# A change to a kernel

A Trainium2 kernel in raw Bass. Each change is traced through the code before it is run; then its result is given, and at the end why.

## The inputs

From the reference program:

~~~python
kernel_name = 'mk_rec_standalone_d1_rec_r8_85f9b7'
~~~

The reference program's inputs, by name, type and shape:

~~~text
r_sequence_ids: int32 [2048, 200]
r_retrieved_indices: int32 [2048, 50]
L0_rec_item_embeddings: float32 [12500, 512]
L0_rec_W_rec: float32 [512, 512]
L0_rec_b_rec: float32 [512]
L0_rec_gate_W: float32 [512, 1024]
L0_rec_gate_b: float32 [512]
L0_rec_proj_W: float32 [12500, 512]
L0_rec_proj_b: float32 [12500]
~~~

## The kernel

This version passes the check below. Parts that the changes do not touch are left out, as marked.

~~~python
import itertools
from collections import deque
from contextlib import ExitStack
import concourse.bass as bass
from concourse import mybir
F32 = mybir.dt.float32
F16 = mybir.dt.float16
BF16 = mybir.dt.bfloat16
I32 = mybir.dt.int32
I16 = mybir.dt.int16
U8 = mybir.dt.uint8
ALU = mybir.AluOpType
ACT = mybir.ActivationFunctionType
AX = mybir.AxisListType
P = 128
G = 512
KH = 4
H = 512
QUAD = 4
UNIT = 8
RING = 6
STAGE = 3
CVT = 3
SLOT = 2
GROUPS = 7
LANES = 2
LANE = 4
# ... lines 28 to 30 left out
ROWS = 4
ROW_SLOTS = 3
BANKS = 5
COUNT_BANKS = 3
# ... lines 35 to 53 left out
}
WEIGHTS = dict(sum=1, high=(3, 3, 4), low=(3, 3, 4))
STRIPS = dict(square=(34, 36), sum=(36, 38), high=(38, 41), low=(41, 44))
# ... lines 57 to 62 stand in the diff
        self.users, self.items, self.hidden = users, items, hidden
        self.low_seq = seq_len - P
        self.chunks = -(-items // P)
        self.pairs = self.chunks // 2
        self.groups = users // G
        self.blocks = users // P
        self.quads = G // QUAD
        self.units = G // UNIT
        self.width = next(n for n in range(512, 0, -1) if items % n == 0)
        self.strips = items // self.width
# ... lines 73 to 78 left out
    def quads_by(self, i, half=1):
# ... lines 80 to 82 left out
    def place_batches(self):
# ... lines 84 to 93 left out
        done = 0
        for batch in self.batches:
            while not free:
# ... lines 97 to 108 left out
                if r == self.rounds - 1:
                    late.append((done + 2, (self.group_of[b, 0], ("ret", b))))
                done += 1
# ... lines 112 to 115 left out
        assert self.mid_until > 0
def pooling_program(nc, pl, ids, ret_ids, emb, w_rec_t, b_rec, w_gate_t, b_gate, proj_t, proj_b,
                    emb_parts, pool_dram, ret_dram, out):
    NQ, NP, NG, NB, K = pl.chunks, pl.pairs, pl.groups, pl.blocks, pl.top_k
# ... lines 120 to 130 stand in the diff
        return 1 + max(n for n, step in enumerate(STEPS) if step[0] <= t)
    strip_steps = {"square": {9: 2}, "sum": {10: 2}, "high": {12: 2}, "low": {12: 2}}
    for t in range(3, TURNS):
        if t < NS:
            strip_steps["square"][begun(t - 1)] = t
            strip_steps["sum"][begun(t - 1) + 2] = t
        wide = len(LOADS[t - 1][1]) > 1
# ... lines 138 to 140 left out
    with ExitStack() as scope:
        def sem(name):
            return scope.enter_context(nc.semaphore(name))
        def sb(name, shape, dt):
            return scope.enter_context(nc.sbuf_tensor(name, shape, dt))
        counts = sb("counts", [P, 2 * NQ * G], U8)
        ring = sb("ring", [P, RING * 2 * 2 * H], F16)
        mid = sb("mid", [P, STAGE * 4096 + CVT * 2048], U8)
        keys = sb("keys", [P, 12288 + 2 * 8 * NQ * 2 * 2], U8)
        row_hots_t = sb("row_hots", [P, 2 * 8 * P * 2], F16)
        gathered = sb("gathered", [P, GROUPS * SLOT, H], F32)
# ... lines 152 to 165 left out
        fused_unscale = sb("fused_unscale", [P, NG], F32)
        weight_sq = sb("weight_sq", [P, 4], F32)
        strip_sq = sb("strip_sq", [P, NS], F32)
        strip_scale = sb("strip_scale", [P, NS], F32)
        strip_unscale = sb("strip_unscale", [P, NS], F32)
        out_scale = sb("out_scale", [P, 2, 2], F32)
        def part_of(tile, at, bytes_, dt):
            return tile[:, at:at + bytes_].bitcast(dt)
# ... lines 174 to 191 left out
        side = 2 * NQ * G // 2
# ... lines 193 to 224 left out
        SW = KH * W
# ... lines 226 to 230 left out
        bias_at = parts_at + 2 * 2 * SW * 2
        bias = part_of(counts, bias_at, 2 * W * 4, F32).rearrange("p (s w) -> p s w", s=2)
        strip_pairs = -(-(2 * SW * 4) // (2 * G))
        bias_pairs = -(-(bias_at + 2 * W * 4 - side) // (2 * G))
        slots_at = bias_at + 2 * W * 4
        slots_at += -slots_at % 64
        slots = [gathered[:, SLOT * a:SLOT * (a + 1)] for a in range(GROUPS)]
        slots.append(part_of(mid, 8192, 4096, F32).rearrange("p (a h) -> p a h", a=SLOT))
        slots += [part_of(counts, slots_at + 4096 * a, 4096, F32).rearrange("p (a h) -> p a h", a=SLOT) for a in range(3)]
        assert slots_at + 3 * 4096 <= 2 * NQ * G
        rows = ring[:, 0:ROW_SLOTS * ROWS * W * 2].bitcast(F32).rearrange("p (s v w) -> p s v w", s=ROW_SLOTS, v=ROWS)
# ... lines 242 to 247 stand in the diff
        dense_ps = [count_ps[:, 1], count_ps[:, 2]]
        def logit_bank(n):
# ... lines 250 to 287 left out
        raw_in = sem("raw_in")
        dense_made = sem("dense_made")
        dense_moved = sem("dense_moved")
# ... lines 291 to 308 left out
        fused_low = sem("fused_low")
# ... lines 310 to 313 left out
        strip_scaled = sem("strip_scaled")
        strip_high = sem("strip_high")
        strip_low = sem("strip_low")
# ... lines 317 to 323 stand in the diff
                eng.wait_ge(pooled_done, KH * (g + 1))
            else:
                eng.wait_ge(pair_pooled, g * (NP - 1) + i + 1)
# ... lines 327 to 355 left out
        def adds_in_last(i):
            first, last = ADDS_PASS[NG - 2:NG]
            return first + (last - first) * pass_work[i] // pass_work[-1]
        def adds_by_block(n):
            first, last = ADDS_PASS[NG - 1], len(pl.adds)
# ... lines 361 to 363 left out
        proj = proj_t.rearrange("(k p) i -> p k i", p=P)
        block0 = scope.enter_context(nc.Block())
        @block0.sync
        def _(sp):
            def load_ids(g):
                if g > 0:
                    sp.wait_ge(ids_ready, g)
                sp.dma_start(raw, ids[:, g]).then_inc(ids_in, 16)
            def load_stage(i):
                sp.dma_start(staged(i), table[:, 2 * i:2 * i + 2]).then_inc(staged_in(i)[0], 16)
            def store_parts(i):
                sp.wait_ge(low_made, i + 1)
                sp.dma_start(parts[:, 2 * i:2 * i + 2], ring_v[:, i % RING]).then_inc(ring_stored[i % RING], 16)
            def load_parts(p):
                i = p % NP
                wait_pair(sp, p - RING)
                if p - RING < NP:
                    sp.wait_ge(ring_stored[p % RING], 16 * ((p - RING) // RING + 1))
                sp.wait_ge(ring_stored[i % RING], 16 * (i // RING + 1))
                sp.dma_start(ring_v[:, p % RING], parts[:, 2 * i:2 * i + 2]).then_inc(ring_in[p % RING], 16)
            def store_pool(g):
                sp.wait_ge(pooled_moved, KH * (g + 1))
                sp.dma_start(pool_dram[g], pool_out).then_inc(pool_stored, 16)
            def load_pool(g):
                sp.wait_ge(pool_stored, 16 * (g + 1))
                if g > 0:
                    sp.wait_ge(fused_low, g)
                else:
                    sp.wait_ge(weight_low, 3)
                sp.dma_start(pool_t, pool_dram[g]).then_inc(pool_in, 16)
            def load_strip(t):
                c = LOADS[t][0]
                if t >= 2:
                    sp.wait_ge(strip_low, t - 1)
                sp.dma_start(strip[:, t % 2], proj[:, :, c * W:(c + 1) * W]).then_inc(strip_in[t % 2], 16)
            def load_bias(t):
                c = LOADS[t][0]
                if t >= 2:
# ... lines 402 to 407 stand in the diff
            sp.dma_start(b_gate_t[:], b_gate).then_inc(biases_in, 16)
            for n in range(NORM):
                if n >= 3:
                    sp.wait_ge(norm_squared, n - 2)
                if n == 8:
                    load_ids(1)
                sp.dma_start(norm_stage[:, n % 3], emb[:, n * NORM_CHUNKS * H:(n + 1) * NORM_CHUNKS * H])\
# ... lines 415 to 425 left out
            for g in range(1, NG):
                for i in range(NP):
# ... lines 428 to 432 left out
                    if g == NG - 2:
                        if i == 38:
                            sp.wait_ge(cvt_made, g * NP + 32)
                            sp.dma_start(raw_gate, w_gate_t.rearrange("(k p) n -> p k n", p=P)).then_inc(gate_in, 16)
                        if i == 46:
                            sp.wait_ge(cvt_made, g * NP + 40)
                            sp.dma_start(raw_rec, w_rec_t.rearrange("(k p) n -> p k n", p=P)).then_inc(rec_in, 16)
                    if g == NG - 1:
# ... lines 441 to 444 left out
                        if i == 34:
                            sp.wait_ge(cvt_made, (NG - 1) * NP + strip_pairs)
                            load_strip(0)
                            load_strip(1)
            sp.wait_ge(cvt_made, (NG - 1) * NP + bias_pairs)
            load_bias(0)
            store_pool(NG - 1)
            for t in range(TURNS):
                if t + 2 < TURNS:
                    load_strip(t + 2)
                if t == 4:
                    load_pool(2)
                if t == 20:
# ... lines 458 to 463 stand in the diff
            def column(block, n):
                return bass.IndirectOffsetOnAxis(ret_rows[:, block * K + n:block * K + n + 1], 0)
            def gather_batch(block, r):
                group = pl.group_of[block, r]
                event = pl.freed_by[block, r]
                if event is not None:
# ... lines 470 to 472 left out
                    elif kind == "cvt":
                        pool.wait_ge(cvt_made, NG * NP)
# ... lines 475 to 488 left out
            def gather_lane(block, turn):
                lane = block if block < LANES else 0
                for n in range(turn * LANE, min(turn * LANE + LANE, K)):
                    a = n % LANE
                    to, landed = gathered[:, lane * LANE + a], sum_in[lane][a]
                    if turn == 0:
                        pool.indirect_dma_start(to, None, source, column(block, n)).then_inc(landed, 16)
                    else:
                        pool.wait_ge(landed, lane_landed(block, a) - 16 * len(range(a, K, LANE)) + 16 * turn)
                        pool.indirect_dma_start(to, None, source, column(block, n), compute_op=ALU.add).then_inc(landed, 16)
# ... lines 499 to 517 left out
            def load_ret(g):
# ... lines 519 to 521 left out
                if g == 0:
                    pool.wait_ge(quad_counted, NG * pl.quads)
                else:
                    pool.wait_ge(gate_used, g)
                pool.dma_start(ret_raw, ret_dram[:, 4 * g:4 * g + 4]).then_inc(raw_in, 16)
            stored = SUMMED
            for index, (block, r) in enumerate(pl.batches):
# ... lines 529 to 551 left out
                if event is not None and event[0] == "add":
                    while stored < NB and event[1] > pl.last_add[stored]:
                        store_ret(stored)
                        stored += 1
                gather_batch(block, r)
            while stored < NB:
# ... lines 558 to 563 stand in the diff
                dve.drain()
                dve.wait_ge(ids_in, 16 * (g + 1))
                dve.scalar_tensor_tensor(asked_i, raw, 0.0, raw, ALU.is_lt, ALU.max)
                dve.drain()
                dve.tensor_scalar(item_i, asked_i, float(pl.items), -1.0, ALU.min, ALU.add)
# ... lines 569 to 579 left out
            def make_hots(n):
# ... lines 581 to 588 left out
                dve.tensor_tensor(chunk_hots[:, n % 2], cols[:, :, 0:NQ].broadcast_to((P, 8, NQ, 2)),
                                  ck.broadcast_to((P, 8, NQ, 2)), ALU.is_equal).then_inc(hots_made, 1)
            def split_low(i):
                dve.wait_ge(high_made, i + 1)
                dve.scalar_tensor_tensor(ring_v[:, i % RING, :, 1, :], staged(i), small[:, 1:2],
                                         ring_v[:, i % RING, :, 0, :], ALU.mult, ALU.subtract).then_inc(low_made, 1)
# ... lines 595 to 630 left out
            def users_over_rows(g):
                dve.wait_ge(dense_moved, 12 * g + 8)
                dve.drain()
                dve.tensor_tensor(user_t, user_t, ret_t, ALU.subtract)
            def mix(g, part):
                dve.drain()
                if part == 0:
                    dve.wait_ge(dense_moved, 12 * (g + 1))
                    dve.tensor_tensor(user_t, user_t, gate_t, ALU.mult)
                    dve.drain().then_inc(gate_used, 1)
                else:
                    dve.tensor_tensor(user_t, user_t, ret_t, ALU.add).then_inc(fused_made, 1)
# ... lines 643 to 648 left out
            def fused_part(g, part):
                return fused[g // 2][:, part, :, (g % 2) * G:(g % 2 + 1) * G]
            def low_fused(g):
                dve.wait_ge(fused_high, g + 1)
                dve.scalar_tensor_tensor(fused_part(g, 1), user_t, fused_scale[:, g:g + 1], fused_part(g, 0),
                                         ALU.mult, ALU.subtract).then_inc(fused_low, 1)
            def scale_strip(c):
                dve.wait_ge(strip_summed, c + 1)
                dve.drain()
                scale_from_squares(dve, spare_ps[:, c % 2:c % 2 + 1], expo[:], strip_scale[:, c:c + 1],
                                   strip_unscale[:, c:c + 1])
                dve.drain().then_inc(strip_scaled, 1)
            def low_strip(t):
                c = LOADS[t][0]
                dve.wait_ge(strip_high, t + 1)
                dve.scalar_tensor_tensor(strip_parts[:, t % 2, 1], strip[:, t % 2], strip_scale[:, c:c + 1],
                                         strip_parts[:, t % 2, 0], ALU.mult, ALU.subtract).then_inc(strip_low, 1)
            def scale_out(t, first, last):
                c, at = LOADS[t][0], first - LOADS[t][1][0]
# ... lines 668 to 673 stand in the diff
                    dve.drain()
                    scale_from_squares(dve, spare_ps[:, 8 + w:9 + w], expo[:], weight_scale[:, w:w + 1],
                                       weight_unscale[:, w:w + 1])
                dve.drain()
                dve.tensor_scalar(user_unscale, weight_unscale[:, 0:1], small[:, 2:3], None, ALU.mult)
                dve.drain().then_inc(weight_scaled, 1)
            def low_weight(w):
                scale = weight_scale[:, 0:1] if w == 0 else weight_scale[:, 1:2]
                dve.wait_ge(weight_high, w + 1)
                dve.scalar_tensor_tensor(weight_parts[w][:, 1], weight_raws[w], scale, weight_parts[w][:, 0],
                                         ALU.mult, ALU.subtract).then_inc(weight_low, 1)
            def low_pool(g):
                dve.wait_ge(pool_high, g + 1)
                dve.scalar_tensor_tensor(pool_parts[:, 1], pool_t, small[:, 1:2], pool_parts[:, 0],
                                         ALU.mult, ALU.subtract).then_inc(pool_low, 1)
# ... lines 689 to 696 left out
            def low_both(g, part):
                if part == 0:
                    dve.wait_ge(both_high, 2 * g + 1)
                    dve.scalar_tensor_tensor(user_parts[:, 1], user_t, both_scale[:, g:g + 1], user_parts[:, 0],
                                             ALU.mult, ALU.subtract).then_inc(both_low, 1)
                else:
                    dve.wait_ge(both_high, 2 * g + 2)
                    for half in range(2):
                        at = slice(half * KH // 2, (half + 1) * KH // 2)
                        dve.scalar_tensor_tensor(ret_low[half], ret_t[:, at], both_scale[:, g:g + 1], ret_high[:, at],
                                                 ALU.mult, ALU.subtract).then_inc(both_low, 1)
# ... lines 708 to 773 left out
            for g in range(NG):
# ... lines 775 to 778 left out
                made = 2
# ... lines 780 to 820 left out
            for n, (t, g, b) in enumerate(STEPS):
                r, v = divmod(n, ROWS)
                if v == 0 and r >= ROW_SLOTS:
                    dve.wait_ge(rows_stored[r % ROW_SLOTS], 16 * (r // ROW_SLOTS))
                if n == begun(t):
                    dve.wait_ge(bias_in[t % 2], 16 * (t // 2 + 1))
                one = out_scale[:, t % 2, g - LOADS[t][1][0]:g - LOADS[t][1][0] + 1]
                first, both = logit_bank(n - 1), bias[:, t % 2:t % 2 + 1].broadcast_to((P, 2, W))
                if v % 2 == 1 and first + 1 < BANKS:
                    dve.wait_ge(logits_made, n + 1)
                    dve.scalar_tensor_tensor(rows[:, r % ROW_SLOTS, v - 1:v + 1], banks_ps[:, first:first + 2, 0:W],
                                             one, both, ALU.mult, ALU.add).then_inc(logits_moved, 2)
                elif v % 2 == 1:
                    for m in (n - 1, n):
                        dve.wait_ge(logits_made, m + 1)
                        dve.scalar_tensor_tensor(rows[:, r % ROW_SLOTS, m % ROWS], banks_ps[:, logit_bank(m), 0:W],
                                                 one, bias[:, t % 2], ALU.mult, ALU.add).then_inc(logits_moved, 1)
                if n in strip_steps["sum"]:
                    scale_strip(strip_steps["sum"][n])
                if n in strip_steps["low"]:
# ... lines 841 to 848 stand in the diff
                    scale_out(0, 1, 2)
                    scale_out(1, 1, 2)
                    dve.drain()
                if n == LOGITS[3]["flow"]:
                    for made in range(NS, TURNS):
                        if low_at[made] <= n < ended(made) and 3 in LOADS[made][1]:
                            scale_out(made, 3, 4)
# ... lines 856 to 861 stand in the diff
                g, k = divmod(q, pl.quads)
                act.wait_ge(quad_counted, q + 1)
                act.activation(counts_v[:, g % 2, :, k * QUAD:(k + 1) * QUAD],
                               count_ps[:, q % COUNT_BANKS, 0:QUAD * NQ].rearrange("p (u c) -> p c u", u=QUAD),
                               ACT.Copy).then_inc(quad_moved, 1)
# ... lines 867 to 877 left out
            def widen(p):
# ... lines 879 to 883 left out
                act.activation(cvt[:, p % CVT], counts_v[:, g % 2, 2 * i:2 * i + 2], ACT.Copy).then_inc(cvt_made, 1)
            def square_weight(w):
                act.wait_ge((rec_in, gate_in, gate_in)[w], 16)
                act.wait_ge(cvt_made, (NG - 2) * NP + 8)
# ... lines 888 to 891 left out
            def high_weight(w):
# ... lines 893 to 895 left out
                scale = weight_scale[:, 0:1] if w == 0 else weight_scale[:, 1:2]
# ... lines 897 to 935 left out
            def high_fused(g):
# ... lines 937 to 943 left out
                act.activation(fused[g // 2][:, 0, :, (g % 2) * G:(g % 2 + 1) * G], user_t, ACT.Copy,
                               scale=fused_scale[:, g:g + 1]).then_inc(fused_high, 1)
# ... lines 946 to 964 left out
            def square_strip(c):
                act.wait_ge(strip_in[c % 2], 16 * (c // 2 + 1))
                if c > 2:
                    act.wait_ge(logits_made, ended(c - 2))
# ... lines 969 to 971 left out
            def high_strip(t):
                c = LOADS[t][0]
                act.wait_ge(strip_in[t % 2], 16 * (t // 2 + 1))
                act.wait_ge(strip_scaled, c + 1)
                if t >= 2:
                    act.wait_ge(logits_made, ended(t - 2))
                act.activation(strip_parts[:, t % 2, 0], strip[:, t % 2], ACT.Copy, scale=strip_scale[:, c:c + 1])\
                    .then_inc(strip_high, 1)
            def store_rows(r):
                t, g, b = STEPS[r * ROWS]
                c = LOADS[t][0]
                first = g * GROUP_BLOCKS
# ... lines 984 to 993 stand in the diff
            for q in range(pl.quads):
                move_quad(q)
                if q % 7 == 6 and squared < NORM:
# ... lines 997 to 1004 left out
            for g in range(NG):
                moved = 0
                for i in range(NP):
# ... lines 1008 to 1023 left out
                    else:
                        dense_step(i, PASS)
                        for c in range(2):
                            if STRIPS["square"][c] == i:
                                square_strip(c)
                            if STRIPS["high"][c] == i:
                                act.wait_ge(cvt_made, NP * (NG - 1) + strip_pairs + strip_pairs)
                                high_strip(c)
            for n in range(LAST):
                if n in strip_steps["square"]:
                    square_strip(strip_steps["square"][n])
                dense_step(n, LOGITS)
                if n in strip_steps["high"]:
# ... lines 1037 to 1047 stand in the diff
                pe.wait_ge(ids_ready, g + 1)
                if g > 0:
                    pe.wait_ge(recip_made, g)
                asked = present[:].rearrange("p (k t v) -> p k t v", t=2, v=2)
                for part in range(2):
                    last = pe.matmul(spare_ps.rearrange("p (k v) -> p k v", v=2), ones_h[:], asked[:, :, part, :],
                                     start=(part == 0), stop=(part == 1))
                last.then_inc(present_counted, 1)
            def count_quad(q):
# ... lines 1057 to 1059 left out
                slot = q // 2 % 2
                for u in range(QUAD):
                    pair, v = divmod(q % 2 * QUAD + u, 2)
                    to = count_ps[:, q % COUNT_BANKS, u * NQ:(u + 1) * NQ]
                    for part in range(2):
                        last = pe.matmul(to, row_hots[:, slot, pair * 2 + part, :, v],
                                         chunk_hots[:, slot, pair * 2 + part, :, v],
                                         start=(part == 0), stop=(part == 1))
                last.then_inc(quad_counted, 1)
            def pool_half(g, i, half):
# ... lines 1070 to 1076 left out
                for m in range(half * KH // 2, (half + 1) * KH // 2):
                    if i == 0 and g > 0:
                        pe.wait_ge(pooled_moved, KH * (g - 1) + m + 1)
                    for c in range(2):
                        for part in range(2):
                            last = pe.matmul(pooled_ps[:, m], ring_v[:, p % RING, c, part, m * P:(m + 1) * P],
# ... lines 1083 to 1088 left out
            def split_products(to, weights, high, low, m, first, last):
                for k in range(KH):
                    for at, (w, x) in enumerate(((0, high[k]), (0, low[k]), (1, high[k]))):
                        done = pe.matmul(to, weights[:, w, k, m * P:(m + 1) * P], x,
                                         start=(first and k == 0 and at == 0), stop=(last and k == KH - 1 and at == 2))
                return done
            def dense_piece(g, s):
                z = 12 * g + s
                kind, m = ORDER[g][s]
                to = dense_ps[s % 2]
                if z >= 2:
                    pe.wait_ge(dense_moved, z - 1)
                if kind == USER:
# ... lines 1102 to 1104 left out
                    last = split_products(to, w_rec, high, low, m, True, True)
                elif kind == TURN:
                    pe.wait_ge(raw_in, 16 * (g + 1))
                    for b in range(4):
                        last = pe.transpose(to[:, b * P:(b + 1) * P], ret_raw[:, b, m * P:(m + 1) * P], identity[:])
                else:
# ... lines 1111 to 1114 left out
                    last = split_products(to, w_gate[:, :, KH:2 * KH], high, low, m, False, True)
# ... lines 1116 to 1162 left out
            def make_logits(n):
# ... lines 1164 to 1170 left out
                if n >= BANKS:
                    pe.wait_ge(logits_moved, n - BANKS + 1)
                at_user = (g % 2 * GROUP_BLOCKS + b) * P
                for k in range(KH):
                    for at, (f, w) in enumerate(((0, 0), (0, 1), (1, 0))):
                        last = pe.matmul(banks_ps[:, logit_bank(n), 0:W], fused[g // 2][:, f, k, at_user:at_user + P],
                                         strip_parts[:, t % 2, w, k, :],
                                         start=(k == 0 and at == 0), stop=(k == KH - 1 and at == 2))
                last.then_inc(logits_made, 1)
# ... lines 1180 to 1187 left out
            for g in range(NG):
                counted = 0
                for i in range(NP):
# ... lines 1191 to 1194 left out
                    for half in range(2):
                        while g + 1 < NG and counted < pl.quads_by(i, half):
                            count_quad((g + 1) * pl.quads + counted)
                            counted += 1
                        pool_half(g, i, half)
                    if g == NG - 1:
# ... lines 1201 to 1203 left out
                                sum_strip(c)
            for n in range(LAST):
                make_logits(n)
# ... lines 1207 to 1212 stand in the diff
    dve.tensor_scalar(expo, expo, float(EXP_BIAS + 2), None, ALU.add)
    dve.drain()
    dve.tensor_scalar(expo, expo, 1, None, ALU.logical_shift_right)
    dve.drain()
    dve.tensor_scalar(expo, expo, -1.0, float(2 * EXP_BIAS + F16_TOP + 1), ALU.mult, ALU.add)
# ... lines 1218 to 1220 left out
    dve.tensor_scalar(scale.bitcast(I32), expo, 23, None, ALU.logical_shift_left)
    dve.drain()
    dve.tensor_scalar(expo, expo, -1.0, float(2 * EXP_BIAS), ALU.mult, ALU.add)
    dve.drain()
    dve.tensor_scalar(unscale.bitcast(I32), expo, 23, None, ALU.logical_shift_left)
def kernel(r_sequence_ids, r_retrieved_indices, L0_rec_item_embeddings, L0_rec_W_rec, L0_rec_b_rec,
# ... lines 1227 to 1233 left out
    users, seq_len = seq.shape
    pl = Plan(seq_len, ret.shape[1], users, items, hidden)
# ... lines 1236 to 1260 left out
~~~

## The check

Each version is built for the chip and then run in the instruction-level simulator with its race detector on. The run must end, and the outputs must be finite and agree with the reference within bounds. A version can fail by a data race, a semaphore race, a deadlock, NaN or inf, wrong values, a read of memory that it has not written, or a refusal by the build. The simulator fills memory that was never written with NaN and refuses most reads of bytes that still belong to an earlier tile. The race detector takes semaphore waits and drains, with what follows from them, as order. Queue order serves between TensorE's matmuls and transposes, except in the row-tile case below; on another engine it does not order a compute instruction's write after an earlier compute instruction's read, whatever the distance. It also counts as data races, when nothing orders them, two engines on one PSUM bank and 32-partition quadrant, reads included; two matmuls from different row tiles of one tiling mode into one bank and quadrant; and two Pool instructions in which different Q7 cores both read or both write the same 16 partitions, the cores being counted from each operand's start partition. A wait on an engine's compute instruction covers its earlier compute instructions. Most reads of SBUF or PSUM bytes last written under another tensor's name are refused, padding included.

## Change 1, to the kernel above

~~~diff
--- before.py
+++ after.py
@@ -57,6 +57,8 @@
 ADDS_PASS = (0, 28, 56, 114)
 ADDS_END = 225
 ALONE = 17
+USERS_AT, USERS_STEPS = 270, 12
+SUMS_AT = (296, 320)
 class Plan:
     def __init__(self, seq_len, top_k, users, items, hidden):
         self.seq_len, self.top_k = seq_len, top_k
@@ -120,11 +122,14 @@
     NS, W = pl.strips, pl.width
     GROUP_BLOCKS = G // P
     LOADS = [(c, (0, 1)) for c in range(NS)] + [(c, (2,)) for c in range(ALONE)]
-    LOADS += [(c, (2, 3)) for c in range(ALONE, NS)] + [(c, (3,)) for c in range(ALONE)]
+    LOADS += [(c, (3,)) for c in range(ALONE)]
     TURNS = len(LOADS)
     STEPS = [(t, g, b) for g in range(2) for t in range(2) for b in range(GROUP_BLOCKS)]
     STEPS += [(t, g, b) for t in range(2, TURNS) for g in LOADS[t][1] for b in range(GROUP_BLOCKS)]
     LAST = len(STEPS)
+    PAIRS = (NS - ALONE) // 2
+    FOURS = 4 * PAIRS
+    B11, B21, B22, T1, T2, T4, T3 = range(7)
     def begun(t):
         return min(n for n, step in enumerate(STEPS) if step[0] == t)
     def ended(t):
@@ -242,6 +247,22 @@
         fused = [part_of(area, 0, 2 * KH * 2 * G * 2, F16).rearrange("p (t k u) -> p t k u", t=2, k=KH)
                  for area in (keys, mid)]
         banks_ps = scope.enter_context(nc.psum_tensor("banks_ps", [P, KH + COUNT_BANKS + 1, 512], F32))
+        pair_raw = part_of(counts, 0, 2 * SW * 4, F32).rearrange("p (s k w) -> p s k w", s=2, k=KH)
+        pair_parts = [part_of(area, at, 7 * SW * 2, F16).rearrange("p (i t k w) -> p i t k w", i=7, t=2, k=2)
+                      for area, at in ((gathered[:].rearrange("p a h -> p (a h)").bitcast(U8), 0), (counts, 2 * SW * 4))]
+        pair_sums = part_of(counts, slots_at, 3 * SW * 2, F32).rearrange("p (i k w) -> p i k w", i=3, k=2)
+        pair_bias = row_hots_t[:].bitcast(F32)[:, 0:4 * W].rearrange("p (z s w) -> p z s w", z=2, s=2)
+        whole = part_of(counts, 2 * SW * 4, 8192, F32).rearrange("p (k u) -> p k u", k=KH)
+        user_sums = part_of(counts, 2 * SW * 4 + 8192, 8192, F32).rearrange("p (i k u) -> p i k u", i=4, k=2)
+        sum_parts = part_of(keys, 0, 16384, F16).rearrange("p (g t i k u) -> p g t i k u", g=2, t=2, i=4, k=2)
+        bias_step = part_of(counts, 44032, W * 4, F32)
+        first_out, fifth_out, first_sum, second_up, third_up, fourth_sum, second_sum, third_sum = [
+            part_of(counts, side + W * 4 * i, W * 4, F32) for i in range(8)]
+        pair_few = part_of(keys, 16384, 160, F32)
+        pair_scale = pair_few[:, 0:2 * PAIRS].rearrange("p (n f) -> p n f", f=2)
+        pair_unscale = pair_few[:, 2 * PAIRS:3 * PAIRS]
+        four_scale = pair_few[:, 3 * PAIRS:5 * PAIRS].rearrange("p (n g) -> p n g", g=2)
+        assert 2 * SW * 4 + 7 * SW * 2 <= 44032 and 44032 + W * 4 <= side
         pooled_ps = banks_ps[:, 0:KH]
         count_ps = banks_ps[:, KH:KH + COUNT_BANKS]
         spare_ps = banks_ps[:, KH + COUNT_BANKS]
@@ -317,7 +338,37 @@
         logits_made = sem("logits_made")
         logits_moved = sem("logits_moved")
         rows_stored = [sem(f"rows_stored{s}") for s in range(ROW_SLOTS)]
-        last_stored = sem("last_stored")
+        pair_raw_in = sem("pair_raw_in")
+        pair_bias_in = [sem(f"pair_bias_in{s}") for s in range(2)]
+        pair_scaled = sem("pair_scaled")
+        pair_summed = sem("pair_summed")
+        pair_high = sem("pair_high")
+        pair_low = sem("pair_low")
+        users_summed = sem("users_summed")
+        users_high = sem("users_high")
+        users_low = sem("users_low")
+        p1_made, p2_made, p3_made, p4_made, p5_made, p6_made, p7_made = [sem(f"p{i}_made") for i in range(1, 8)]
+        first_moved = sem("first_moved")
+        fifth_moved = sem("fifth_moved")
+        first_summed = sem("first_summed")
+        second_raised = sem("second_raised")
+        third_raised = sem("third_raised")
+        fourth_summed = sem("fourth_summed")
+        second_summed = sem("second_summed")
+        third_summed = sem("third_summed")
+        def pair_source(i):
+            if i in (B11, B21, B22):
+                return pair_raw[:, i // B22, (0, 2, 2)[i]:(2, 4, 4)[i]]
+            return pair_raw[:, 1, 0:2] if i == T3 else pair_sums[:, i - T1]
+        def pair_factor(p, i):
+            plain = 1 if i in (B11, B21, T4) else 0
+            return pair_scale[:, p, plain:plain + 1]
+        def four_of(q):
+            return q // 4, 2 + q % 4 // 2, q % 2
+        def product_bank(i):
+            return banks_ps[:, i - 1, 0:W]
+        def four_moved(q, n):
+            return LAST + 4 * q + n
         def wait_pair(eng, p):
             g, i = divmod(p, NP)
             if i == NP - 1:
@@ -402,6 +453,22 @@
                     sp.wait_ge(logits_moved, ended(t - 2))
                 sp.dma_start(bias[:, t % 2], proj_b.rearrange("(a n) -> a n", a=1)[:, c * W:(c + 1) * W]
                              .broadcast_to((P, W))).then_inc(bias_in[t % 2], 16)
+            def load_pair(p):
+                if p == 0:
+                    sp.wait_ge(dense_made, 12 * NG)
+                    sp.wait_ge(fused_low, NG)
+                else:
+                    sp.wait_ge(pair_low, 7 * p)
+                for s in range(2):
+                    c = ALONE + 2 * p + s
+                    sp.dma_start(pair_raw[:, s], proj[:, :, c * W:(c + 1) * W]).then_inc(pair_raw_in, 16)
+            def load_pair_bias(p):
+                c = ALONE + 2 * p
+                if p >= 2:
+                    sp.wait_ge(logits_moved, four_moved(4 * (p - 1), 0))
+                sp.dma_start(pair_bias[:, p % 2].rearrange("p s w -> p (s w)"),
+                             proj_b.rearrange("(a n) -> a n", a=1)[:, c * W:(c + 2) * W].broadcast_to((P, 2 * W)))\
+                    .then_inc(pair_bias_in[p % 2], 16)
             load_ids(0)
             sp.dma_start(ret_rows[:], ret_ids).then_inc(ret_ids_in, 16)
             sp.dma_start(b_rec_t[:], b_rec).then_inc(biases_in, 16)
@@ -458,6 +525,15 @@
                     load_pool(3)
                 if t + 1 < TURNS:
                     load_bias(t + 1)
+                if t == NS + ALONE + 4:
+                    load_pair(0)
+                    load_pair_bias(0)
+                    load_pair_bias(1)
+                if t == NS + ALONE + 12:
+                    load_pair(1)
+            for p in range(2, PAIRS):
+                load_pair(p)
+                load_pair_bias(p)
         @block0.gpsimd
         def _(pool):
             source = emb.rearrange("p (c h) -> (p c) h", h=H)
@@ -558,6 +634,29 @@
                 store_ret(stored)
                 stored += 1
             load_ret(3)
+            for q in range(FOURS):
+                p, g, j = four_of(q)
+                if q % 4 == 0:
+                    pool.wait_ge(pair_bias_in[p % 2], 16 * (p // 2 + 1))
+                    pool.drain()
+                    pool.tensor_tensor(bias_step, pair_bias[:, p % 2, 1], pair_bias[:, p % 2, 0], ALU.subtract)
+                    pool.drain()
+                pool.wait_ge(first_moved, q + 1)
+                if q > 0:
+                    pool.wait_ge(logits_moved, four_moved(q - 1, 1))
+                pool.tensor_tensor(first_sum, first_out, pair_bias[:, p % 2, 0], ALU.add).then_inc(first_summed, 1)
+                pool.wait_ge(second_summed, q + 1)
+                pool.drain()
+                pool.tensor_tensor(second_up, second_sum, bias_step, ALU.add).then_inc(second_raised, 1)
+                pool.wait_ge(third_summed, q + 1)
+                if q > 0:
+                    pool.wait_ge(logits_moved, four_moved(q - 1, 2))
+                pool.tensor_tensor(third_up, third_sum, bias_step, ALU.add).then_inc(third_raised, 1)
+                pool.wait_ge(fifth_moved, q + 1)
+                if q > 0:
+                    pool.wait_ge(logits_moved, four_moved(q - 1, 4))
+                pool.drain()
+                pool.tensor_tensor(fourth_sum, second_up, fifth_out, ALU.add).then_inc(fourth_summed, 1)
         @block0.vector
         def _(dve):
             def prepare_ids(g):
@@ -668,6 +767,67 @@
                 dve.drain()
                 dve.tensor_scalar(out_scale[:, t % 2, at:at + last - first], fused_unscale[:, first:last],
                                   strip_unscale[:, c:c + 1], None, ALU.mult)
+            def scale_pairs():
+                scales = strip_scale[:, ALONE:NS].rearrange("p (n s) -> p n s", s=2)
+                unscales = strip_unscale[:, ALONE:NS].rearrange("p (n s) -> p n s", s=2)
+                dve.wait_ge(dense_made, 12 * NG)
+                dve.drain()
+                dve.tensor_tensor(pair_scale[:, :, 0], scales[:, :, 0], scales[:, :, 1], ALU.min)
+                dve.tensor_tensor(pair_unscale, unscales[:, :, 0], unscales[:, :, 1], ALU.max)
+                dve.drain()
+                dve.tensor_scalar(pair_scale[:, :, 1], pair_scale[:, :, 0], 1.0 / 16, None, ALU.mult)
+                for g in (2, 3):
+                    dve.tensor_scalar(four_scale[:, :, g - 2], pair_unscale, fused_unscale[:, g:g + 1], 16.0, ALU.mult, ALU.mult)
+                dve.drain()
+                dve.tensor_scalar(pair_scale[:, :, 0], pair_scale[:, :, 0], 0.25, None, ALU.mult)
+                dve.drain().then_inc(pair_scaled, 1)
+            def join_users(g):
+                dve.drain()
+                dve.tensor_tensor(whole, fused_part(g, 0), fused_part(g, 1), ALU.add)
+            def sum_users(g, i):
+                half = G // 2
+                dve.drain()
+                if i == 1:
+                    dve.tensor_tensor(user_sums[:, 0], whole[:, 0:2, half:], whole[:, 2:4, half:], ALU.add)
+                elif i == 2:
+                    dve.tensor_tensor(user_sums[:, 1], user_sums[:, 0], whole[:, 0:2, :half], ALU.subtract)
+                elif i == 3:
+                    dve.tensor_tensor(user_sums[:, 2], whole[:, 0:2, :half], whole[:, 0:2, half:], ALU.subtract)
+                else:
+                    dve.tensor_tensor(user_sums[:, 3], whole[:, 2:4, :half], user_sums[:, 1], ALU.subtract)
+                    dve.drain().then_inc(users_summed, 1)
+            def low_users(g):
+                dve.wait_ge(users_high, g - 1)
+                dve.scalar_tensor_tensor(sum_parts[:, g - 2, 1], user_sums, 0.25, sum_parts[:, g - 2, 0],
+                                         ALU.mult, ALU.subtract).then_inc(users_low, 1)
+            def sum_pair(p, i):
+                b11, b21, b12, b22 = [pair_raw[:, s, k:k + 2] for s in range(2) for k in (0, 2)]
+                dve.drain()
+                if i == 0:
+                    if p == 0:
+                        dve.wait_ge(raw_in, 16 * NG)
+                    dve.wait_ge(pair_raw_in, 32 * (p + 1))
+                    done = dve.tensor_tensor(pair_sums[:, 0], b12, b11, ALU.subtract)
+                elif i == 1:
+                    done = dve.tensor_tensor(pair_sums[:, 1], b22, pair_sums[:, 0], ALU.subtract)
+                elif i == 2:
+                    done = dve.tensor_tensor(pair_sums[:, 2], b21, pair_sums[:, 1], ALU.subtract)
+                else:
+                    done = dve.tensor_tensor(b12, b22, b12, ALU.subtract)
+                done.then_inc(pair_summed, 1)
+            def low_pair(p, i):
+                dve.wait_ge(pair_high, 7 * p + i + 1)
+                dve.scalar_tensor_tensor(pair_parts[p % 2][:, i, 1], pair_source(i), pair_factor(p, i),
+                                         pair_parts[p % 2][:, i, 0], ALU.mult, ALU.subtract).then_inc(pair_low, 1)
+            def prepare_pair(p, quarter, at):
+                if p is None:
+                    return
+                if quarter == 0:
+                    sum_pair(p, at)
+                elif quarter == 2:
+                    low_pair(p, at)
+                elif quarter == 3 and at < 3:
+                    low_pair(p, 4 + at)
             def scale_weights():
                 dve.wait_ge(weight_summed, 1)
                 for w in range(2):
@@ -841,8 +1001,9 @@
                     made = strip_steps["low"][n]
                     low_strip(made)
                     ready = [group for group in LOADS[made][1] if group == 0 or LOGITS[group]["flow"] < n]
-                    scale_out(made, ready[0], ready[-1] + 1)
-                    dve.drain()
+                    if ready:
+                        scale_out(made, ready[0], ready[-1] + 1)
+                        dve.drain()
                 dense_scales(n, LOGITS)
                 dense_parts(n, LOGITS)
                 if n == LOGITS[1]["flow"]:
@@ -856,6 +1017,57 @@
                     dve.drain()
                 for k in range(adds_by_block(n - 1), adds_by_block(n)):
                     add_batch(k)
+                if n == USERS_AT:
+                    scale_pairs()
+                for g in (2, 3):
+                    at = n - USERS_AT - USERS_STEPS * (g - 2)
+                    if at == 0:
+                        join_users(g)
+                    if 1 <= at <= 4:
+                        sum_users(g, at)
+                    if at == 8:
+                        low_users(g)
+                for p in range(2):
+                    at = n - SUMS_AT[p]
+                    if 0 <= at < 4:
+                        sum_pair(p, at)
+                    if 6 <= at < 13:
+                        low_pair(p, at - 6)
+            for q in range(FOURS):
+                p, g, j = four_of(q)
+                r = LAST // ROWS + q
+                slot, one = rows[:, r % ROW_SLOTS], four_scale[:, p, g - 2:g - 1]
+                ahead = p + 1 if 1 <= p < PAIRS - 1 else None
+                dve.wait_ge(p6_made, q + 1)
+                dve.wait_ge(first_summed, q + 1)
+                if q > 0:
+                    dve.wait_ge(second_raised, q)
+                dve.scalar_tensor_tensor(second_sum, product_bank(6), one, first_sum, ALU.mult, ALU.add)\
+                    .then_inc(second_summed, 1)
+                prepare_pair(ahead, q % 4, 0)
+                dve.wait_ge(rows_stored[r % ROW_SLOTS], 16 * (r // ROW_SLOTS))
+                dve.wait_ge(p2_made, q + 1)
+                dve.scalar_tensor_tensor(slot[:, 0], product_bank(2), one, first_sum, ALU.mult, ALU.add)\
+                    .then_inc(logits_moved, 1)
+                dve.wait_ge(p7_made, q + 1)
+                if q > 0:
+                    dve.wait_ge(third_raised, q)
+                dve.drain()
+                dve.scalar_tensor_tensor(third_sum, product_bank(7), one, second_sum, ALU.mult, ALU.add)\
+                    .then_inc(third_summed, 1)
+                prepare_pair(ahead, q % 4, 1)
+                dve.wait_ge(p5_made, q + 1)
+                dve.wait_ge(fifth_moved, q + 1)
+                dve.wait_ge(third_raised, q + 1)
+                dve.scalar_tensor_tensor(slot[:, 3], product_bank(5), one, third_up, ALU.mult, ALU.add).then_inc(logits_moved, 1)
+                prepare_pair(ahead, q % 4, 2)
+                dve.wait_ge(p4_made, q + 1)
+                dve.scalar_tensor_tensor(slot[:, 2], product_bank(4), one, third_sum, ALU.mult, ALU.add).then_inc(logits_moved, 1)
+                prepare_pair(ahead, q % 4, 3)
+                dve.wait_ge(p3_made, q + 1)
+                dve.wait_ge(fourth_summed, q + 1)
+                dve.scalar_tensor_tensor(slot[:, 1], product_bank(3), one, fourth_sum, ALU.mult, ALU.add)\
+                    .then_inc(logits_moved, 1)
         @block0.scalar
         def _(act):
             def move_quad(q):
@@ -984,10 +1196,32 @@
                 act.wait_ge(logits_moved, ROWS * (r + 1))
                 act.dma_start(out.rearrange("(b p) i -> p b i", p=P)[:, first:first + ROWS, c * W:(c + 1) * W],
                              rows[:, r % ROW_SLOTS]).then_inc(rows_stored[r % ROW_SLOTS], 16)
-            def store_last_rows(v):
-                act.wait_ge(logits_moved, LAST - ROWS + v + 1)
-                act.dma_start(out.rearrange("(b p) i -> p b i", p=P)[:, pl.blocks - ROWS + v, (ALONE - 1) * W:ALONE * W],
-                             rows[:, (LAST // ROWS - 1) % ROW_SLOTS, v]).then_inc(last_stored, 16)
+            def high_users(g):
+                act.wait_ge(users_summed, g - 1)
+                act.wait_ge(logits_made, 2 * GROUP_BLOCKS * NS)
+                act.activation(sum_parts[:, g - 2, 0], user_sums, ACT.Copy, scale=0.25).then_inc(users_high, 1)
+            def high_pair(p, i):
+                act.wait_ge(pair_scaled, 1)
+                if i in (B11, B21, B22):
+                    act.wait_ge(pair_raw_in, 32 * (p + 1))
+                else:
+                    act.wait_ge(pair_summed, 4 * p + i - T1 + 1)
+                if p == 0:
+                    act.wait_ge(raw_in, 16 * NG)
+                elif p == 1:
+                    act.wait_ge(users_low, 2)
+                else:
+                    act.wait_ge(p3_made, 4 * (p - 1))
+                act.activation(pair_parts[p % 2][:, i, 0], pair_source(i), ACT.Copy, scale=pair_factor(p, i))\
+                    .then_inc(pair_high, 1)
+            def store_four(q):
+                p, g, j = four_of(q)
+                c, r = ALONE + 2 * p, LAST // ROWS + q
+                at = g * GROUP_BLOCKS + j
+                act.wait_ge(logits_moved, four_moved(q, 4))
+                act.dma_start(out.rearrange("(b p) i -> p b i", p=P)[:, at:at + 3:2, c * W:(c + 2) * W],
+                             rows[:, r % ROW_SLOTS].rearrange("p (b s) w -> p b (s w)", b=2))\
+                    .then_inc(rows_stored[r % ROW_SLOTS], 16)
             act.wait_ge(columns_made, 1)
             act.activation(norm[:, 0:1], ones_f[:, 0:1], ACT.Sigmoid)
             squared = 0
@@ -1037,11 +1271,36 @@
                     high_strip(strip_steps["high"][n])
                 if n >= ROWS + 2 and n % ROWS == 2:
                     store_rows(n // ROWS - 1)
-            for v in range(ROWS):
-                store_last_rows(v)
-            act.wait_ge(last_stored, 16 * ROWS)
+                for g in (2, 3):
+                    if n == USERS_AT + USERS_STEPS * (g - 2) + 6:
+                        high_users(g)
+                for p in range(2):
+                    if 4 <= n - SUMS_AT[p] < 11:
+                        high_pair(p, n - SUMS_AT[p] - 4)
+            for q in range(FOURS):
+                p, g, j = four_of(q)
+                one = four_scale[:, p, g - 2:g - 1]
+                act.wait_ge(p1_made, q + 1)
+                if q == 0:
+                    act.wait_ge(strip_low, TURNS)
+                    act.wait_ge(pair_scaled, 1)
+                else:
+                    act.wait_ge(first_summed, q)
+                act.activation(first_out, product_bank(1), ACT.Copy, scale=one).then_inc(first_moved, 1)
+                if q == 0:
+                    store_rows(LAST // ROWS - 1)
+                else:
+                    store_four(q - 1)
+                act.wait_ge(p5_made, q + 1)
+                if q > 0:
+                    act.wait_ge(fourth_summed, q)
+                act.activation(fifth_out, product_bank(5), ACT.Copy, scale=one).then_inc(fifth_moved, 1)
+                if 1 <= p < PAIRS - 1 and q % 4 > 0:
+                    for i in ((0, 1), (2, 3, 4), (5, 6))[q % 4 - 1]:
+                        high_pair(p + 1, i)
+            store_four(FOURS - 1)
             for s in range(ROW_SLOTS):
-                act.wait_ge(rows_stored[s], 16 * len(range(s, LAST // ROWS - 1, ROW_SLOTS)))
+                act.wait_ge(rows_stored[s], 16 * len(range(s, LAST // ROWS + FOURS, ROW_SLOTS)))
         @block0.tensor
         def _(pe):
             def count_present(g):
@@ -1207,6 +1466,48 @@
                 if n in strip_steps["sum"]:
                     sum_strip(strip_steps["sum"][n])
                 dense_step(n, LOGITS)
+            def product(to, users, strips, made):
+                for k in range(2):
+                    for f, w in ((0, 0), (0, 1), (1, 0)):
+                        last = pe.matmul(to, users[:, f, k], strips[:, w, k], start=(k == 0 and f == 0 and w == 0),
+                                         stop=(k == 1 and f == 1))
+                last.then_inc(made, 1)
+            def users_of(q, row, column):
+                p, g, j = four_of(q)
+                at = g % 2 * G + (j + 2 * row) * P
+                return fused[g // 2][:, :, 2 * column:2 * column + 2, at:at + P]
+            def sums_of(q, i):
+                p, g, j = four_of(q)
+                return sum_parts[:, g - 2, :, i - 1, :, j * P:(j + 1) * P]
+            for q in range(FOURS):
+                strips = pair_parts[q // 4 % 2]
+                if q == 0:
+                    pe.wait_ge(logits_moved, LAST)
+                    pe.wait_ge(users_low, 2)
+                    pe.wait_ge(dense_moved, 12 * NG)
+                else:
+                    pe.wait_ge(first_moved, q)
+                pe.wait_ge(pair_low, 7 * (q // 4 + 1))
+                product(product_bank(1), users_of(q, 0, 0), strips[:, B11], p1_made)
+                if q > 0:
+                    pe.wait_ge(second_summed, q)
+                product(product_bank(6), sums_of(q, 2), strips[:, T2], p6_made)
+                if q > 0:
+                    pe.wait_ge(logits_moved, four_moved(q - 1, 1))
+                product(product_bank(2), users_of(q, 0, 1), strips[:, B21], p2_made)
+                if q > 0:
+                    pe.wait_ge(third_summed, q)
+                product(product_bank(7), sums_of(q, 3), strips[:, T3], p7_made)
+                if q > 0:
+                    pe.wait_ge(fifth_moved, q)
+                    pe.wait_ge(logits_moved, four_moved(q - 1, 2))
+                product(product_bank(5), sums_of(q, 1), strips[:, T1], p5_made)
+                if q > 0:
+                    pe.wait_ge(logits_moved, four_moved(q - 1, 3))
+                product(product_bank(4), users_of(q, 1, 1), strips[:, T4], p4_made)
+                if q > 0:
+                    pe.wait_ge(logits_moved, four_moved(q - 1, 4))
+                product(product_bank(3), sums_of(q, 4), strips[:, B22], p3_made)
 def scale_from_squares(dve, squares, expo, scale, unscale):
     dve.tensor_scalar(expo, squares.bitcast(I32), 23, None, ALU.logical_shift_right)
     dve.drain()
~~~

### Trace

1. The hunks, in order.
- Constants `USERS_AT`, `USERS_STEPS`, `SUMS_AT`.
- `LOADS` drops the `(2, 3)` turns; `PAIRS`, `FOURS` and the indices `B11..T3` are added.
- New views: `pair_raw`, `pair_parts[1]`, `pair_sums`, `whole`, `user_sums`, `bias_step` and eight sum rows in `counts`; `pair_parts[0]` in `gathered`; `pair_bias` in `row_hots_t`; `sum_parts` and `pair_few` in `keys`.
- `last_stored` is replaced by new semaphores; `product_bank(i)` is bank i-1.
- SP: `load_pair`, `load_pair_bias` and their calls.
- Pool: a loop of four adds per q.
- DVE: scale, sum and low helpers, an `if ready` guard, and a loop of six PSUM reads per q.
- ACT: `high_users`, `high_pair`, `store_four`, a loop of two PSUM reads per q, and a new final wait.
- PE: seven products per q into banks 0, 5, 1, 6, 4, 3, 2.

2. PSUM bank 4 (`product_bank(5)`) has two readers, `act.activation(fifth_out, product_bank(5), ...)` and DVE `slot[:, 3]`. DVE has `wait_ge(fifth_moved, q + 1)` first. The PE rewrite waits for `fifth_moved >= q` and `four_moved(q - 1, 2)`. `logits_moved` counts the DVE order slot 0, 3, 2, 1, so count 2 is `slot[:, 3]`. Closed.

3. Other banks, for q > 0. Bank 0 waits `first_moved >= q`; bank 5 `second_summed >= q`; bank 1 count 1 (`slot[:, 0]`); bank 6 `third_summed >= q`; bank 3 count 3 (`slot[:, 2]`); bank 2 count 4 (`slot[:, 1]`). Each wait names that bank's reader. At q = 0, `logits_moved >= LAST` and `dense_moved >= 12 * NG` cover the logit and dense banks. Each product starts with `start` at k=0, f=0, w=0 and stops at k=1, f=1. Bank 7 is not used.

4. Pool operands. All are SBUF, fp32, and start at partition 0 with 128 partitions, so each core keeps its own 16 partitions. No PSUM operand reaches Pool.

5. Pool rows across trips.
- `first_sum`: DVE reads it in `second_sum` and `slot[:, 0]`; Pool waits `four_moved(q - 1, 1)`, which covers both.
- `first_out`: ACT waits `first_summed >= q`.
- `second_sum`: DVE waits `second_raised >= q`. Its own read in `third_sum` of q-1 is covered because `first_summed >= q + 1` follows Pool's wait on `third_summed >= q`.
- `second_up`: a `pool.drain()` stands before the write, and another before the read in `fourth_sum`.
- `third_up`: waits count 2. `fourth_sum`: waits count 4. `fifth_out`: ACT waits `fourth_summed >= q`.
- `third_sum`: `third_raised >= q` plus `dve.drain()`. Its read in `slot[:, 2]` follows `third_raised >= q + 1`.
- `bias_step`: drains on both sides.

Every pair has an order.

6. `rows` slots. DVE waits `rows_stored[r % 3] >= 16 * (r // 3)`, the count of earlier stores to that slot. With `r = LAST // 4 + q`, the store of r-3 is `store_four(q - 3)`, issued in ACT trip q-2. `store_rows(LAST // ROWS - 1)` replaces the removed `store_last_rows`, and the final range grows from `LAST // ROWS - 1` to `LAST // ROWS + FOURS`. The counts agree.

7. Cycle test for trip q. ACT needs p1, which needs `first_moved >= q`. `store_four(q - 1)` needs DVE trip q-1, which needs only `fifth_moved >= q`. For `ahead = p + 1`: quarter 0 sums; ACT makes highs 0,1 at the end of trip 4p+1, 2,3,4 at 4p+2, and 5,6 at 4p+3. DVE in quarter 2 calls `low_pair` 2 after `slot[:, 3]`. It needs ACT past `fifth_out` of q. That needs p5, whose waits are all on q-1, and `fourth_summed >= q`. The same holds for lows 5 and 6 in quarter 3, with low 5 after `third_sum`. `p3_made >= 4 * (p - 1)` for pair p+1 is 4p, the last trip of pair p-1, which used the same `pair_parts` half. No cycle appears.

8. Two DMAs share `pair_raw_in`, and every wait is for `32 * (p + 1)`, the full sum. The next pair is issued only after `pair_low >= 7 * p`. Low 7p comes after all highs and sums that read `pair_raw`. The Trainium skill, "DMA: Bandwidth & Descriptors", warns against waits on partial counts; none occurs here.

9. `pair_bias_in[p % 2]`. For p = 2 the load waits `four_moved(4, 0) = LAST + 16`, the end of q = 3. That follows `fourth_summed >= 4`, so Pool has read the bias of pair 0 and passed its wait for 16. The p = 0 write into `row_hots_t` follows `dense_made >= 12 * NG` on SP, which is after all `count_quad` on PE. With `load_pair(0)`'s other wait, `fused_low >= NG`, which follows the `mix` reads of `gate_t` in the same bytes, closed.

10. In-place `b12 = b22 - b12`. A drain orders it after the i = 0 read. `pair_source` gives B11 → `[0, 0:2]`, B21 → `[0, 2:4]`, B22 → `[1, 2:4]`, so ACT never reads raw b12 before the overwrite. T3 has i = 6 and waits `4p + 4`; T1, T2, T4 wait 4p+1 to 4p+3. `pair_sums` of p+1 is rewritten after a drain, and after low 5 of p waited on its high.

11. The algebra, with S1 = A21+A22, S2 = S1-A11, S3 = A11-A21, S4 = A12-S2, T1 = B12-B11, T2 = B22-T1, T3 = B22-B12, T4' = B21-T2.
- `slot[0]` = P2+P1 = C11.
- `second_sum` = P1+P6; `third_sum` adds P7.
- `slot[2]` = P4' + U3, with P4' = A22·T4', gives C21.
- `slot[3]` = U3+P5 = C22; `slot[1]` = U2+P5+P3 = C12. The `bias_step` turns bias 0 into bias 1 for both.
- `at:at + 3:2` picks blocks j and j+2, with `(b s)` matching slots 0,1 and 2,3.

12. Scales. Plain users (P1, P2, P4) meet B11, B21, T4 at 1/16. Sums at 0.25 meet strips at 0.25. Every product carries 1/16, undone by `16.0` in `four_scale`. `join_users` adds high and low; the printed `low_fused` computes `user_t * scale - high`, so the sum is the scaled value. S4 and T2, T4 sum at most four and four terms, divided by 4 or 16, and T2 has three terms at 0.25, so f16 range holds.

13. First use of reused bytes. `sum_parts` overwrites `keys`, that is `fused[0]`, after `logits_made >= 8 * NS`, the end of groups 0 and 1. `pair_few` at 16384 lies past the 16384 bytes of `fused[0]`. `whole` and `user_sums` share bytes with `pair_parts[1]`; `high_pair(1)` waits `users_low >= 2`. `join_users(3)` at n = 282 follows `low_users(2)` at 278 and a drain. The eight rows at `side` overlay `strip`: ACT waits `strip_low >= TURNS`, and the others follow `first_moved`. Eight rows are 32W bytes, equal to `2 * SW * 4`. `pair_parts[0]` and `pair_sums` wait `raw_in >= 16 * NG`; `load_ret(3)` follows all stores on Pool, and its first lines are left out.

14. Timing constants. If NS = 25, W is about 500, PAIRS = 4, TURNS = 59, LAST = 336; `pair_few` needs 20 floats of 40; the assert reads 16000 + 28000 = 44000 ≤ 44032, which fits. Then `load_pair(0)` is at t = 46 (steps 284 on), before SUMS_AT 296. `load_pair(1)` at t = 54 waits `pair_low >= 7` (n = 308). SP has by then issued strip 56 and bias 55, so nothing before n = 308 is held. The last step, `low_pair(1, 6)` at n = 332, is below 336. The group-3 turns begin at n = 268; `LOGITS[3]["flow"]` and the dense buffer offsets in `counts` are left out.

15. Weighing. No printed line gives a fault: banks, rows, semaphore counts and algebra all close. The riskiest new access is the shared read of bank 4, closed by `dve.wait_ge(fifth_moved, q + 1)`. What remains lies in unseen offsets under `whole` and `pair_raw`, guarded by `dense_made >= 12 * NG`. The forecast is a pass.

Verdict before the run: it passes the check (chance of passing: 66 in 100).

### Result

The version passed the check.

## Why change 1 passed

A near version failed with a data race:

~~~text
PsumBankConflict: PSUM bank conflict (core 0): DVE READ(banks_ps) and the earlier Activation READ(banks_ps) both use PSUM bank 4, partitions 0-31, and nothing orders them: the earlier instruction is Activation instruction #1040 and engine DVE is only synchronized with Activation instructions through #1038.
Prior Instruction I-10551 : ACT Activation wait:S[p5_made]>=1 out=[dt.float32@counts_set+13044:[[25088, 128], [1, 500]]] in=[dt.float32@banks_ps_set+2048:[[4096, 128], [1, 500]], 0, dt.float32@keys_set+4108:[[4640, 128], [1, 1]], 0] func=ActivationFunctionType.Copy  update:S[fifth_moved]++1
[cut]
~~~

From that version to this one:

~~~diff
--- before.py
+++ after.py
@@ -1058,4 +1058,5 @@
                 prepare_pair(ahead, q % 4, 1)
                 dve.wait_ge(p5_made, q + 1)
+                dve.wait_ge(fifth_moved, q + 1)
                 dve.wait_ge(third_raised, q + 1)
                 dve.scalar_tensor_tensor(slot[:, 3], product_bank(5), one, third_up, ALU.mult, ALU.add).then_inc(logits_moved, 1)
~~~

The riskiest new place is `product_bank(5)`, which is `banks_ps[:, 4]`. Of the seven product banks, it alone has two readers: ScalarE in `act.activation(fifth_out, product_bank(5), ...)` and VectorE in the `scalar_tensor_tensor` into `slot[:, 3]`. The rule comes from the check: two engines on one bank and quadrant race, reads included. The Trainium skill, "PSUM — Partial Sum Buffer", states that such a pair raises `PSUM_COLLISION` on trn2 and that colliding readers mostly get wrong data.

`dve.wait_ge(fifth_moved, q + 1)` keeps it right, because `fifth_moved` is incremented by the ScalarE read itself. The near version lacked this line. Both engines then waited only on `p5_made`. The other wait, `third_raised`, leads through Pool back to `first_moved`, an earlier ScalarE instruction. The message fits: I-10551 waits on `p5_made>=1`, reads `banks_ps_set+2048` (bank 4 at 512 elements a bank) and updates `fifth_moved`, while DVE was synchronized only through #1038, likely the `first_out` copy. The DVE instruction is cut from the message; it is likely the `slot[:, 3]` read at q = 0.

The reverse order also holds: the next ScalarE read follows `p5_made`, and PE waits for `four_moved(q - 1, 2)` first. On a chip: not run.

The trace in hindsight. Step 2 decided it: it found both readers of bank 4 and closed them with `dve.wait_ge(fifth_moved, q + 1)`, the line the near version lacked. Step 14 guessed NS = 25, and the message bears it out. A `counts` row of 25088 fp32 is 100352 bytes, so NQ = 98; with W = 500 the only item count that fits 98 chunks is 12500, which gives 25 strips. Its count "SP has by then issued strip 56 and bias 55" is right, since `load_strip(t + 2)` and `load_bias(t + 1)` stand ahead of `load_pair(1)` at t = 54. Step 7 is too narrow where it says that DVE trip q-1 "needs only `fifth_moved >= q`": when `ahead` is set, quarters 2 and 3 also wait on `pair_high` from `high_pair` calls that ScalarE issues after `fifth_out` of that trip. Those calls stand before `store_four(q - 1)`, so there is still no cycle. Steps 13 and 14 rested on left-out lines: `load_ret`, `LOGITS[3]["flow"]`, the dense offsets. The pass settles, in the simulator, the doubts about bytes under `whole` and `pair_raw`.

To carry over. When a change gives one matmul result in PSUM to both ScalarE and VectorE, check that one reader waits on the semaphore of the other reader's own instruction, or of a later compute instruction or drain of that engine, directly or through another engine; a shared wait on the producer does not order the two reads.
